# A change to a kernel

A Trainium2 kernel in Tile. Each change is traced through the code before it is run; then its result is given, and at the end why.

## The inputs

The reference program's inputs, by name, type and shape:

~~~text
x: float32 [4, 512, 512]
ctx_1024: float32 [4, 512, 256]
L0_xattn_Wq: float32 [128, 256]
L0_xattn_bq: float32 [128]
L0_xattn_Wk: float32 [128, 256]
L0_xattn_bk: float32 [128]
L0_ffn_ln1_w: float32 [512]
L0_ffn_ln2_w: float32 [512]
L0_ffn_wq: float32 [512, 2048]
L0_ffn_wk: float32 [512, 2048]
L0_ffn_wv: float32 [512, 2048]
L0_ffn_wo: float32 [2048, 512]
L0_ffn_gate_w: float32 [16, 512]
L0_ffn_eg_w: float32 [16, 352, 512]
L0_ffn_eu_w: float32 [16, 352, 512]
L0_ffn_ed_w: float32 [16, 512, 352]
L0_ffn_sg_w: float32 [704, 512]
L0_ffn_su_w: float32 [704, 512]
L0_ffn_sd_w: float32 [512, 704]
~~~

## The kernel

This version passes the check below. Parts that the changes do not touch are left out, as marked.

~~~python
import math
from contextlib import ExitStack
import concourse.bass as bass
import concourse.tile as tile
from concourse import mybir
from concourse.masks import make_identity
from concourse._compat import with_exitstack
F16 = mybir.dt.float16
F32 = mybir.dt.float32
I32 = mybir.dt.int32
U32 = mybir.dt.uint32
AF = mybir.ActivationFunctionType
ALU = mybir.AluOpType
AX = mybir.AxisListType
P = 128
B, S, D = 4, 512, 512
T = B * S
C = D // P
NT = S // P
CC = 256 // P
H, HD = 16, 128
G = 8
HG = H // G
GW = HG * HD
E, K, I = 16, 6, 352
SI = 704
G2 = 2 * I
IP = 3 * P
SR = SI - 5 * P
LB = T // P
CAP = 832
STEPS, DC = (3, 10), 32
CAPS = [CAP - DC * sum(r >= s for s in STEPS) for r in range(E)]
OFFS = [1 + sum(CAPS[:r]) for r in range(E + 1)]
FB = min(CAPS) // P
CUT = FB // 2 * P
CW = CAP - CUT
HB = 64
ON = 60
ROWS = E * T + 1
WS = 256.0
HS = 16.0
VS = 64.0
PS = 4096.0
GS = 8.0
LAG = 1
MLAG = 2
PSC = 1.0 / (HS * WS)
@with_exitstack
def xattn_moe_block_kernel(ctx: ExitStack, tc: tile.TileContext, x, xT, ctxT, wqkx, bqk, ln1, ln2,
                           wqk, wv, wo, gate, ew0, ew1, ed, sgu, sd, out, stop=None):
    nc = tc.nc
    const = ctx.enter_context(tc.tile_pool(name="const", bufs=1))
    hpool = ctx.enter_context(tc.tile_pool(name="hpool", bufs=4))
    dram = ctx.enter_context(tc.tile_pool(name="dram", bufs=1, space=bass.MemoryType.DRAM))
    psum = ctx.enter_context(tc.tile_pool(name="psum", bufs=1, space=bass.MemoryType.PSUM))
    NB = dict(a=3, s=3, w=2)
    def bank(tag, name):
        return psum.tile([P, 512], F32, tag=tag, name=name, bufs=NB[tag])
    pin = tc.keep_in_program_order
    def split(hi, lo, src, scale):
        return (nc.scalar.activation(hi, src, AF.Copy, scale=scale),
                nc.vector.scalar_tensor_tensor(lo, src, scale, hi, ALU.mult, ALU.subtract))
    def split1(hi, lo, src, eng=nc.vector):
        return (nc.scalar.activation(hi, src, AF.Copy),
                eng.tensor_tensor(lo, src, hi, ALU.subtract))
    def mm3(o, terms, start=True, stop=True, hold=None):
        n = len(terms)
        for j, (lh, ll, rh, rl) in enumerate(terms):
            ins = nc.tensor.matmul(o, lh, rh, start=start and j == 0, stop=False)
            if hold and j == 0:
                after(ins, hold)
            nc.tensor.matmul(o, lh, rl, start=False, stop=False)
            ins = nc.tensor.matmul(o, ll, rh, start=False, stop=stop and j == n - 1)
        return ins
    def flip(o, i):
        return nc.sync.dma_start_transpose(out=o, in_=i)
    def after(ins, first):
        tc.add_manual_dep(ins.ins, first.ins.name,
                          mybir.DependencyInfo(mybir.DependencyClass.NoSync, mybir.DependencyReason.DATA),
                          reason="order on the queue")
    mhalf = const.tile([P, NT], F32, name="mhalf")
    nc.vector.memset(mhalf, -0.5)
    def rsqrt(o, v, eps):
        n = o.shape[1]
        nc.vector.tensor_scalar(o, v, eps, None, ALU.add)
        return nc.gpsimd.tensor_tensor(o, o, mhalf[:, :n], ALU.pow)
    ident = const.tile([P, P], F32, name="ident")
    make_identity(nc, ident)
    tri = const.tile([P, P], F32, name="tri")
# ... lines 91 to 93 left out
    causal = const.tile([P, S], F32, name="causal")
    nc.vector.memset(causal, 0.0)
    nc.vector.tensor_scalar(causal[:, S - P:], tri, -1e9, None, ALU.mult)
    su = const.tile([P, P], F16, name="su")
    nc.vector.tensor_copy(su, tri)
    onesm = const.tile([P, P], F16, name="onesm")
    nc.vector.memset(onesm, 1.0)
    ioi = const.tile([P, E], I32, name="ioi")
    nc.gpsimd.iota(ioi, pattern=[[1, E]], base=0, channel_multiplier=0)
    ioe = const.tile([P, E], F32, name="ioe")
    nc.vector.tensor_copy(ioe, ioi)
    kp1 = const.tile([P, K], F32, name="kp1")
    nc.vector.tensor_scalar(kp1, ioe[:, :K], 1.0, None, ALU.add)
    ebase = const.tile([P, E], F32, name="ebase")
    nc.vector.tensor_scalar(ebase, ioe, float(T), 1.0, ALU.mult, ALU.add)
    iopi = const.tile([P, 1], I32, name="iopi")
    nc.gpsimd.iota(iopi, pattern=[[0, 1]], base=0, channel_multiplier=1)
    iop = const.tile([P, 1], F32, name="iop")
    nc.vector.tensor_copy(iop, iopi)
    hid_d = [dram.tile([P, NT, D], F32, name=f"hid_d{b}") for b in range(B)]
    x1_d = [dram.tile([P, NT, D], F32, name=f"x1_d{b}") for b in range(B)]
    wqk_d = [dram.tile([P, 2048], F16, name=f"wqk_d{h}") for h in range(H)]
    wv_d = [dram.tile([P, 8 * GW], F16, name=f"wv_d{g}") for g in range(G)]
    wo_d = [dram.tile([P, 2 * HG * D], F16, name=f"wo_d{g}") for g in range(G)]
    xs_d = dram.tile([ROWS, 2 * D], F16, name="xs_d")
    r_d = [dram.tile([P, NT, D], F32, name=f"r_d{b}") for b in range(B)]
    y_d = dram.tile([OFFS[E], D], F32, name="y_d")
    yo_d = dram.tile([ROWS, D], F32, name="yo_d")
    cw = const.tile([P, B * NT, K], F32, name="cw")
    tid = const.tile([P, B * NT, K], F32, name="tid")
    slot = const.tile([P, B * NT, K], F32, name="slot")
    slotu = const.tile([P, B * NT, K], U32, name="slotu")
    macc = const.tile([P, E], F16, tag="macc", name="macc0", bufs=3)
    nc.vector.memset(macc, 0.0)
    scat = []
    zz = {}
# ... lines 130 to 132 left out
    rp = rctx.enter_context(tc.tile_pool(name="rp", bufs=1, reuse_waits="tile"))
    h2ps = {}
    bctx = ctx.enter_context(ExitStack())
    def bpool(name, bufs=2, stack=None):
        return (stack or bctx).enter_context(tc.tile_pool(name=name, bufs=bufs, reuse_waits="tile"))
    actx = ctx.enter_context(ExitStack())
    ap_ = actx.enter_context(tc.tile_pool(name="ap", bufs=1, side="right", reuse_waits="tile"))
    at_ = actx.enter_context(tc.tile_pool(name="at", bufs=2, side="right", reuse_waits="tile"))
    asm = actx.enter_context(tc.tile_pool(name="asm", bufs=4, side="right", reuse_waits="tile"))
# ... lines 142 to 149 left out
    def feed(b):
        return nc.gpsimd if b > 1 else nc.sync
    def ctx_load(b):
        t = stg.tile([P, 1024], F32, tag="st", name="ct32").rearrange("p (c s) -> p c s", c=CC)
        feed(b).dma_start(t, ctxT[b])
        return t
    zero = causal[:, :S // 2].bitcast(F16)
    def warm(n, first=None):
        ps = bank("w", "warm")
        for _ in range(n):
            ins = nc.tensor.matmul(ps, onesm, zero, start=True, stop=True)
            if first:
                after(ins, first)
    warm(10)
    ct0 = ctx_load(0)
    wx32 = at_.tile([P, 2 * CC * P], F32, tag="f", name="wx32")
    nc.sync.dma_start(wx32, wqkx.rearrange("p a c d -> p (a c d)"))
    wxp = ap_.tile([P, 2, 2 * CC * P], F16, name="wxp")
    split(wxp[:, 0], wxp[:, 1], wx32, WS)
    bx = ap_.tile([P, 2], F32, name="bx")
    nc.sync.dma_start(bx, bqk)
    ln1b = ap_.tile([P, D], F32, name="ln1b")
    early_st, x2s = {}, {}
    def xattn(b):
        ct32 = ctx_load(b) if b else ct0
        def turned(j):
            t = (stg if b else wg).tile([P, 1024], F32, tag="st" if b else "wo", name="xT32")
            feed(b).dma_start(t, xT[b, j])
            return t
        if b == 0:
            xT32 = [turned(j) for j in range(2)]
        xt = (ap_ if b else x2p).tile([P, NT, D], F32, tag="xt" if b else "x2", name=f"xt{b}")
        feed(b).dma_start(xt, x[b].rearrange("(t p) d -> p t d", p=P))
        if b == 0:
            nc.sync.dma_start(ln1b, ln1.partition_broadcast(P))
            for nm, src in (("wqk0", wqk[0]), ("wv0", wv[0])):
                t = vp.tile([P, NT, 2, GW], F16, tag="vt", name=f"{nm}_st")
                early_st[nm] = t.rearrange("p t a d -> p (t a d)").bitcast(F32)
                nc.sync.dma_start(early_st[nm], src)
        ctp = ap_.tile([P, 2, CC, S], F16, tag="lnp", name="ctp")
        for j, ins in enumerate(split(ctp[:, 0], ctp[:, 1], ct32, HS)):
            if b == 1:
                after(ins, zz["calm"][j])
        spare = dict(pm=[(he, "pe3"), (xp, "h2"), (he, "pe3"), (xp, "x1t")],
                     pn=[(hq, "qk0"), (hq, "qk1"), (he, "pn3"), (rp, "h2p")], hh=[(he, "pn3"), (rp, "h2p")])
        spare.update(hu=spare["pm"], qf=spare["pm"])
        used = {}
        def tmp(nm, dt):
            n = 1024 if dt is F16 else S
            if b:
                return at_.tile([P, n], dt, tag="h" if dt is F16 else "f", name=nm)
            i = used[nm] = used.get(nm, -1) + 1
            pool, tag = spare[nm][i % len(spare[nm])]
            return pool.tile([P, n], dt, tag=tag, name=nm, bufs={"h2": 1, "x1t": 1, "h2p": 4}.get(tag))
        def pair(t):
            return t, t[:, :S], t[:, S:]
        def wide(nm):
            return (ap_ if b else ht).tile([P, 2 * C, S], F16, tag=nm if b else "pt", name=f"{nm}{b}")
        lnp = None if b else wide("lnp")
        ptp = wide("ptp")
        rs = asm.tile([P, NT], F32, name="rs4", bufs=2)
        nb = asm.tile([P, NT], F32, name="nb4", bufs=2)
        def stats():
            mv = asm.tile([P, NT, 2], F32, name="mvs", bufs=2)
            for m in range(NT):
                st = asm.tile([P, 6], F32, name="st")
                ins = nc.vector.bn_stats(st, xt[:, m, :])
                if b < 2:
                    after(ins, zz["hh", 0] if b else zz["sm", 0][1])
                nc.vector.bn_aggr(mv[:, m, :], st)
            ins = nc.vector.tensor_scalar(rs, mv[:, :, 1], 1e-5, PS * PS, ALU.add, ALU.mult)
# ... lines 221 to 226 left out
        def center(t):
            nc.gpsimd.tensor_scalar(xt[:, t, :], xt[:, t, :], nb[:, t:t + 1], None, ALU.add)
        def turn(j, t):
            hi, lo = (lnp[:, o + 2 * j:o + 2 * j + 2, :].rearrange("p c s -> p (c s)") for o in (0, C))
            ins = nc.scalar.activation(hi, t, AF.Copy)
            if b == 0:
                after(ins, zz["qf"])
            nc.gpsimd.tensor_tensor(lo, t, hi, ALU.subtract)
        qk = []
        for a in range(2):
            ps = bank("a", f"xq{b}_{a}")
            w0 = [a * CC * P + c * P for c in range(CC)]
            zz["xq"] = mm3(ps, [(wxp[:, 0, w0[c]:w0[c] + P], wxp[:, 1, w0[c]:w0[c] + P],
                      ctp[:, 0, c, :], ctp[:, 1, c, :]) for c in range(CC)],
                hold=zz["xm", 0, 3] if b == 1 and a >= 1 else None)
            t = ap_.tile([P, 2, S], F16, name=f"xqk{a}")
            qf = tmp("qf", F32)
            nc.scalar.activation(t[:, 0], ps, AF.Identity, bias=bx[:, a:a + 1], scale=PSC)
            zz["qf"] = nc.scalar.activation(qf, ps, AF.Identity, bias=bx[:, a:a + 1], scale=PSC)
            nc.vector.tensor_tensor(t[:, 1], qf, t[:, 0], ALU.subtract)
            qk.append(t)
        if b == 0:
            warm(8, zz["xq"])
# ... lines 250 to 254 left out
        for m in range(NT):
# ... lines 256 to 265 left out
            ps = bank("s", f"en{b}_{m}")
            last = mm3(ps, [(qk[0][:, 0, ml], qk[0][:, 1, ml], qk[1][:, 0], qk[1][:, 1])])
            nm = asm.tile([P, 1], F32, name="nm")
            ins = nc.vector.tensor_reduce(nm, ps, AX.X, ALU.max, negate=True)
            if b == 1:
                after(ins, zz["hh", 0])
            pm = tmp("pm", F32)
            sm = asm.tile([P, 1], F32, name="sm")
            nc.scalar.activation(pm, ps, AF.Exp, bias=nm, accum_out=sm)
            rc = asm.tile([P, 1], F32, name="rc")
            nc.vector.reciprocal(rc, sm)
            nc.vector.tensor_scalar(rc, rc, PS, None, ALU.mult)
            pn, hi, lo = pair(tmp("pn", F16))
            zz["sm", b] = split(hi, lo, pm, rc)
            zz["ptp", b] = flip(ptp[:, :, ml], pn)
            yield
        if b == 0:
            stats()
            after(nc.vector.tensor_scalar(ln1b, ln1b, HS, None, ALU.mult), zz["calm"][1])
            for t in range(NT):
                center(t)
            warm(22, last)
        if b < 2:
            x2s[b] = x2p.tile([P, NT, D], F32, tag="x2", name="x2")
        hT[b] = hpool.tile([P, 2 * C, S], F16, tag="hT", name=f"hT{b}")
        for t in range(NT):
            ps = bank("w", f"xm{b}_{t}")
            tl = slice(t * P, (t + 1) * P)
            xv = xt[:, t, :]
            zz["xm", b, t] = mm3(ps, [(lnp[:, c, tl], lnp[:, C + c, tl], ptp[:, c], ptp[:, C + c]) for c in range(C)])
            nc.vector.scalar_tensor_tensor(xv, ps, rs[:, t:t + 1], xv, ALU.mult, ALU.add)
            q = nc.gpsimd if b else nc.sync
            q.dma_start(x1_d[b][:, t, :], xv)
            st = asm.tile([P, 6], F32, name="st")
            nc.vector.bn_stats(st, xv)
            mv = asm.tile([P, 2], F32, name="mv")
            nc.vector.bn_aggr(mv, st)
            r2 = asm.tile([P, 2], F32, name="r2")
            nc.vector.tensor_scalar(r2[:, 0:1], mv[:, 1:2], 1e-5, None, ALU.add)
            nc.vector.tensor_scalar(r2[:, 1:2], mv[:, 1:2], 1.0 + 1e-6, 1e-11, ALU.mult, ALU.add)
            nc.gpsimd.tensor_tensor(r2, r2, mhalf[:, :2], ALU.pow)
            hu = tmp("hu", F32)
            nc.vector.scalar_tensor_tensor(hu, xv, mv[:, 0:1], ln1b, ALU.subtract, ALU.mult)
            yield
            nb = asm.tile([P, 1], F32, name="nb")
            nc.vector.scalar_tensor_tensor(nb, mv[:, 0:1], -1.0, r2[:, 0:1], ALU.mult, ALU.mult)
            hd = x2s[b][:, t] if b < 2 else tmp("hd", F32)
            nc.gpsimd.tensor_scalar(hd, xv, r2[:, 0:1], nb, ALU.mult, ALU.add)
            if b >= 2:
                q.dma_start(hid_d[b][:, t, :], hd)
            if stop == "A":
                nc.sync.dma_start(out[b, tl], hd)
            yield
            hh, hi, lo = pair(tmp("hh", F16))
            zz["hh", b] = split(hi, lo, hu, r2[:, 1:2])[1]
            zz["hT", b] = flip(hT[b][:, :, tl], hh)
            yield
    if stop == "A":
        for b in range(B):
            for _ in xattn(b):
                pass
        return
    bg = [xattn(b) for b in range(B)]
    def step(b, n=1):
        for _ in range(n):
            next(bg[b], None)
    step(0, 99)
    ln2b = const.tile([P, D], F32, name="ln2b")
    nc.sync.dma_start(ln2b, ln2.partition_broadcast(P))
    after(nc.vector.tensor_scalar(ln2b, ln2b, HS, None, ALU.mult), zz["calm"][1])
    zrow = xp.tile([1, D], F32, tag="x1t", name="zrow", bufs=1)
    nc.vector.memset(zrow, 0.0)
    nc.gpsimd.dma_start(y_d[0:1, :], zrow)
    nc.gpsimd.dma_start(yo_d[0:1, :], zrow)
    g32 = const.tile([P, C * E], F32, name="g32")
    nc.sync.dma_start(g32, gate)
    gtp = const.tile([P, 2, C, E], F16, name="gtp")
    gtf = gtp.rearrange("p a c e -> p a (c e)")
    for j, ins in enumerate(split(gtf[:, 0], gtf[:, 1], g32, WS)):
        after(ins, zz["calm"][j])
    step(1, 1 + 2 * NT)
    shx = {}
    def shared_pool():
        actx.close()
        sp = ctx.enter_context(tc.tile_pool(name="sp", bufs=1, side="right", reuse_waits="tile"))
        shx["p"] = ctx.enter_context(tc.tile_pool(name="ac0", bufs=1, side="right", reuse_waits="tile"))
        shw = shx["w"] = sp.tile([P, 2, C * 2 * SI], F16, name="shw")
        sdw = shx["d"] = sp.tile([P, 2, 6 * D], F16, name="sdw")
        for j in range(0, C * 2 * SI, 1024):
            pieces.append((shw[:, :, j:min(j + 1024, C * 2 * SI)], sgu[:, j:min(j + 1024, C * 2 * SI)]))
        for j in range(0, 6 * D, 1024):
            pieces.append((sdw[:, :, j:j + 1024], sd[:, j:j + 1024]))
    held, partner, seen, soon = {}, {}, set(), {}
    def wqk_of(b, h, behind=None):
        return fetch(b, h // HG, wp, "wqk", 1024, wqk[h], wqk_d[h], f"wqk{h}", behind)
    def wv_of(b, g, behind=None):
        return fetch(b, g, wg, "wv", C * GW, wv[g], wv_d[g], f"wv{g}", behind)
    def wo_of(b, g, behind=None):
        return fetch(b, g, wg, "wo", HG * D, wo[g], wo_d[g], f"wo{g}", behind)
    def fetch(b, g, pool, tag, n, src, scr, nm, behind=None):
        if behind and (nm not in seen or nm in soon):
            return
        if held.get(nm, (None,))[0] == (b, g):
            return None if behind else held.pop(nm)[1]
        w = soon.pop(nm, None)
        if w is None:
            w = pool.tile([P, 2, n], F16, tag=tag, name=f"{nm}_{b}")
            if nm in seen:
                ins = nc.scalar.dma_start(w.rearrange("p a n -> p (a n)"), scr)
                if behind:
                    after(ins, behind)
        if behind:
            soon[nm] = w
            return
        if (b, g) in partner:
            held[nm] = partner[b, g], w
        if nm in seen:
            return w
        seen.add(nm)
        first = nm in early_st
        if first:
            st_ = early_st[nm]
        else:
            st_ = stg.tile([P, 1024], F32, tag="st", name=f"{nm}_st")
            q = nc.sync if nm == "wqk1" else nc.gpsimd
            ins = q.dma_start(st_[:, :n], src)
            if nm == "wqk1":
                after(ins, zz["hT", 0])
        for j, ins in enumerate(split(w[:, 0], w[:, 1], st_[:, :n], WS)):
            if first:
                after(ins, zz["nb"] if j else zz["calm"][0])
        ins = (nc.sync if nm == "wqk0" else nc.gpsimd).dma_start(scr, w.rearrange("p a n -> p (a n)"))
        if nm != "wqk0":
            zz["pad"] = ins
        if nm == "wqk0":
            after(ins, zz["ptp", 0])
        return w
    pieces = []
    loaded = []
    def shared_weights():
        if loaded:
            dst, st_ = loaded.pop()
            for ins in split(dst[:, 0], dst[:, 1], st_, WS):
                pin(ins)
            if not pieces:
                nc.vector.tensor_copy(dst[SR:, 0, D:], dst[:SR, 1, D:])
        if pieces:
            dst, src = pieces.pop(0)
            n = src.shape[1]
            st_ = stg.tile([P, 1024], F32, tag="st", name="shst")[:, :n]
            pin(nc.gpsimd.dma_start(st_, src))
            loaded.append((dst, st_))
    mark = const.tile([1, 1], F16, name="mark")
    def pace(src):
        ins = nc.gpsimd.tensor_copy(mark, src)
        if "rrs" in zz:
            after(ins, zz["rrs"])
        for s in scats:
            after(ins, s)
        scats[:] = [ins]
    def scatter(n):
        while scat and n:
            tt, k = scat.pop(0)
            ins = nc.gpsimd.indirect_dma_start(
                out=xs_d, out_offset=bass.IndirectOffsetOnAxis(ap=slotu[:, tt, k:k + 1], axis=0),
                in_=h2ps[tt], in_offset=None)
            tc.declare_no_dep(ins.ins, group="scat", reason="the slots differ")
            tc.add_to_no_dep_group("scat", ins.ins)
            if scats:
                after(ins, scats[0])
            scats.append(ins)
            n -= 1
    scats = []
    def pad_rows(e):
        r = e * T + CAP + 1 - 3 * HB
        dst = xs_d[r:r + 3 * HB, :].rearrange("r d -> (r d)").rearrange("(p a n) -> p a n", p=P, a=2)
        src = causal[:, :S - P].bitcast(F16).unsqueeze(1).to_broadcast([P, 2, 2 * (S - P)])
        after(nc.gpsimd.dma_start(dst, src), zz["pad"])
    def route1(b, x2):
        ms = bsm.tile([P, NT], F32, name="rms")
        for t in range(NT):
            sq = (he.tile([P, D], F16, tag="pe1", name="rsq") if b == B - 1 else
                  xp.tile([P, D], F16, tag="h2", name="rsq", bufs=1))
            nc.scalar.activation(sq, x2[:, t, :], AF.Square, scale=1.0 / math.sqrt(D),
                                 accum_out=ms[:, t:t + 1])
        rr = bsm.tile([P, NT], F32, name="rrs")
        zz["rrs"] = rsqrt(rr, ms, 1e-6)
        h2T[b] = hpool.tile([P, 2 * C, S], F16, tag="hT", name=f"h2T{b}")
        for t in range(NT):
            tt = b * NT + t
            tl = slice(t * P, (t + 1) * P)
            h2 = (he.tile([P, D], F32, tag="pe3", name="h2") if b == B - 1 else
                  xp.tile([P, D], F32, tag="h2", name="h2", bufs=1))
            nc.vector.scalar_tensor_tensor(h2, x2[:, t, :], rr[:, t:t + 1], ln2b, ALU.mult, ALU.mult)
            h2p = h2ps[tt] = rp.tile([P, 2 * D], F16, tag="h2p", name="h2p", bufs=4)
            split1(h2p[:, :D], h2p[:, D:], h2, nc.vector if b == B - 1 else nc.gpsimd)
            zz["flip"] = flip(h2T[b][:, :, tl], h2p)
            if b < B - 1:
                rest.append((b, t, x2))
        if b == B - 1:
            pace(h2p[0:1, D:D + 1])
            for t, x1t in enumerate(x1s):
                after(nc.gpsimd.tensor_tensor(x1t, x1t, x2[:, t, :], ALU.add), scats[0])
                nc.gpsimd.dma_start(r_d[b][:, t, :], x1t)
    x1s = []
    def last_residual(b):
        for t, (pool, tag) in enumerate([(he, "pn3"), (he, "pn3"), (xp, "x1t"), (xp, "h2")]):
            x1t = pool.tile([P, D], F32, tag=tag, name="x1t", **({} if pool is he else dict(bufs=1)))
            nc.gpsimd.dma_start(x1t, x1_d[b][:, t, :])
            x1s.append(x1t)
    rest = []
    def rest_step():
        if rest:
            b, t, x2 = rest.pop(0)
            x1t = xp.tile([P, D], F32, tag="x1t", name="x1t", bufs=1)
            ins = nc.gpsimd.dma_start(x1t, x1_d[b][:, t, :])
            for s in scats[-1:]:
                after(ins, s)
            nc.gpsimd.tensor_tensor(x1t, x1t, x2[:, t, :], ALU.add)
            nc.gpsimd.dma_start(r_d[b][:, t, :], x1t)
    def route2(b):
        lg = bank("s", f"lg{b}")
        for t in range(NT):
            tl = slice(t * P, (t + 1) * P)
            n = 0
            for c in range(C):
                for a in range(2):
                    for e in range(2):
                        ins = nc.tensor.matmul(lg[:, t * E:(t + 1) * E], h2T[b][:, a * C + c, tl], gtp[:, e, c, :],
                                               start=n == 0, stop=n == 15)
                        if b == B - 1 and n == 0:
                            after(ins, zz["gu"])
                        n += 1
        bs = slice(b * NT, (b + 1) * NT)
        lgv = lg[:, :NT * E].rearrange("p (t e) -> p t e", e=E)
        mx = rp.tile([P, NT], F32, name="gmx", bufs=1)
        nc.vector.tensor_reduce(mx, lgv, AX.X, ALU.max)
        pr = rp.tile([P, NT, E], F32, name="gpr", bufs=1)
        nc.vector.tensor_tensor(pr, lgv, mx.unsqueeze(2).to_broadcast([P, NT, E]), ALU.subtract)
        zz["exp"] = nc.scalar.activation(pr, pr, AF.Exp, scale=PSC)
        sm = rp.tile([P, NT], F32, name="gsm", bufs=1)
        nc.vector.tensor_reduce(sm, pr, AX.X, ALU.add)
        rc = rp.tile([P, NT], F32, name="grc", bufs=1)
        nc.vector.reciprocal(rc, sm)
        nc.vector.tensor_tensor(pr, pr, rc.unsqueeze(2).to_broadcast([P, NT, E]), ALU.mult)
        v8 = rp.tile([P, NT, 8], F32, name="v8", bufs=1)
        i8 = rp.tile([P, NT, 8], U32, name="i8", bufs=1)
# ... lines 513 to 515 left out
        sv = rp.tile([P, NT], F32, name="gsv", bufs=1)
        nc.vector.tensor_reduce(sv, v8[:, :, :K], AX.X, ALU.add)
        rv = rp.tile([P, NT], F32, name="grv", bufs=1)
        nc.vector.reciprocal(rv, sv)
        ix = rp.tile([P, NT, K], F32, name="ix", bufs=1)
        nc.vector.tensor_copy(ix, i8[:, :, :K])
        oh = rp.tile([P, NT * K, E], F32, name="oh", bufs=1)
# ... lines 523 to 525 left out
        mf = rp.tile([P, NT, E], F32, name="mf", bufs=1)
        nc.vector.tensor_reduce(mf, oh.rearrange("p (t k) e -> p t e k", k=K), AX.X, ALU.add)
        mm = rp.tile([P, NT, E], F16, name="mm", bufs=1)
        nc.vector.tensor_copy(mm, mf)
        cs = mf
        for sft in (1, 2, 4, 8):
            nx = rp.tile([P, NT, E], F32, name="rcs", bufs=2)
# ... lines 533 to 537 left out
        zz[b] = oh, mm, cs, pr
    def route3(b):
# ... lines 540 to 543 left out
        for t in range(NT):
            o = rk[:, t * E:(t + 1) * E]
            ins = nc.tensor.matmul(o, su, mm[:, t, :], start=True, stop=False)
            if b == B - 1:
                after(ins, zz["gu"])
            nc.tensor.matmul(o, onesm, macc, start=False, stop=True)
            m2 = const.tile([P, E], F16, tag="macc", name=f"macc{b}_{t}", bufs=3)
            nc.gpsimd.tensor_tensor(m2, macc, mm[:, t, :], ALU.add)
            macc = m2
        rb = rp.tile([P, NT, E], F32, name="rb", bufs=1)
# ... lines 554 to 556 left out
        w4 = rp.tile([P, NT * K, E], F32, name="w4", bufs=1)
# ... lines 558 to 568 left out
        for t in range(NT):
            for k in range(K):
                scat.append((b * NT + t, k))
    vts, aos, qks, pts = {}, {}, {}, {}
    def values(b, g):
        hb = hT[b]
        wvt = wv_of(b, g).rearrange("p a (c d) -> p a c d", c=C)
        vt = vts[b, g] = vp.tile([P, NT, 2, GW], F16, tag="vt", name="vt")
        for t2 in range(0, NT, 2):
# ... lines 578 to 580 left out
            for t in range(t2, t2 + 2):
                tl = slice(t * P, (t + 1) * P)
                mm3(ps[:, t - t2], [(hb[:, c, tl], hb[:, C + c, tl], wvt[:, 0, c], wvt[:, 1, c])
                                    for c in range(C)])
            split(vt[:, t2:t2 + 2, 0], vt[:, t2:t2 + 2, 1], ps, VS * PSC)
    def queries(b, h):
        hb = hT[b]
        wt = wqk_of(b, h).rearrange("p l (a c d) -> p l a c d", a=2, c=C)
        qk = qks[b, h] = []
        pss = [bank("a", f"qk{b}_{h}_{a}") for a in range(2)]
        w = S // 2 if b == h == 0 else S
        for j in range(0, S, w):
# ... lines 593 to 597 left out
        for a, ps in enumerate(pss):
            t = hq.tile([P, 2, S], F16, tag=f"qk{a}", name=f"qkt{a}")
            zz["qk"] = split(t[:, 0], t[:, 1], ps, PSC * (4.0 / math.sqrt(HD) if a == 0 else 0.25))[0]
            qk.append(t)
    def scores(b, h):
        qk = qks[b, h]
        pt = pts[b, h] = ht.tile([P, 2 * NT, S], F16, tag="pt", name="pt")
        for t in range(NT):
# ... lines 606 to 611 left out
            if t == 0:
                low, ps = ps[:, P:], ps[:, :P]
            nc.tensor.matmul(ps[:, :w], qk[0][:, 0, tl], qk[1][:, 0, :w], start=True, stop=False)
            nc.tensor.matmul(ps[:, :w], qk[0][:, 0, tl], qk[1][:, 1, :w], start=False, stop=False)
            nc.tensor.matmul(ps[:, :w], qk[0][:, 1, tl], qk[1][:, 0, :w], start=False, stop=True)
            nm = bsm.tile([P, 1], F32, name="bnm")
            pe = he.tile([P, w], F32, tag=f"pe{t}", name=f"pe{t}")
            nc.vector.tensor_tensor_reduce(pe, ps[:, :w], causal[:, S - w:], -1.0, 3e38, ALU.add, ALU.min, nm)
            sm = bsm.tile([P, 1], F32, name="bsum")
            nc.scalar.activation(pe, pe, AF.Exp, bias=nm, scale=-1.0, accum_out=sm)
            rc = bsm.tile([P, 1], F32, name="brc")
            nc.vector.reciprocal(rc, sm)
            nc.vector.tensor_scalar(rc, rc, PS, None, ALU.mult)
            pn = he.tile([P, 2 * w], F16, tag=f"pn{t}", name=f"pn{t}")
            pv = pn.rearrange("p (k a q) -> p k a q", a=2, q=P)
            split(pv[:, :, 0], pv[:, :, 1], pe.rearrange("p (k q) -> p k q", q=P), rc)
            flip(pt[:, :2 * (t + 1), tl], pn)
    def attend(b, h):
        g, hh = divmod(h, HG)
        vt, pt = vts[b, g], pts[b, h]
        if hh == 0:
            aos[b, g] = vp.tile([P, HG, 2, S], F16, name="ao")
        ao = aos[b, g]
        pv = bank("w", f"av{b}_{h}")
        hl = slice(hh * HD, (hh + 1) * HD)
        for k in range(NT):
            mm3(pv[:, k * P:], [(vt[:, k, 0, hl], vt[:, k, 1, hl], pt[:, 2 * k, k * P:],
                                 pt[:, 2 * k + 1, k * P:])], start=k == 0, stop=k == NT - 1)
        zz["ao"] = split(ao[:, hh, 0], ao[:, hh, 1], pv, 1.0 / PS)[0]
    def project(b, g):
        if b not in x2s:
            x2s[b] = x2p.tile([P, NT, D], F32, tag="x2", name="x2")
            nc.gpsimd.dma_start(x2s[b], hid_d[b])
        ao, x2 = aos[b, g], x2s[b]
        wot = wo_of(b, g).rearrange("p a (c d) -> p a c d", c=HG)
        for t in range(NT):
            tl = slice(t * P, (t + 1) * P)
            ps = bank("w", f"wo{b}_{g}_{t}")
            mm3(ps, [(ao[:, j, 0, tl], ao[:, j, 1, tl], wot[:, 0, j], wot[:, 1, j]) for j in range(HG)])
            nc.vector.scalar_tensor_tensor(x2[:, t, :], ps, 1.0 / (VS * WS), x2[:, t, :], ALU.mult, ALU.add)
    accs = {}
    def residual(b):
        if b not in accs:
            pool = hpool if b else shx["p"]
            accs[b] = pool.tile([P, NT, D], F32, tag="hT", name=f"acc{b}")
            nc.sync.dma_start(accs[b], r_d[b])
        return accs[b]
    def gate_up(b, hid, tmp):
        shw = shx["w"]
        hs = []
        for ic in range(6):
            R = P if ic < 5 else SR
            if ic % 3 == 0:
                hs.append(hid().rearrange("p (i a s) -> p i a s", i=3, a=2))
            h = hs[-1][:, ic % 3]
            def proj(ps, a):
                o0 = ic * 8 * P + a * C * P
                zz["gu"] = mm3(ps, [(shw[:, 0, o0 + c * P:o0 + (c + 1) * P], shw[:, 1, o0 + c * P:o0 + (c + 1) * P],
                          h2T[b][:, c], h2T[b][:, C + c]) for c in range(C)])
# ... lines 671 to 685 left out
    def store(tt, acc):
        nc.sync.dma_start(out[tt // NT, (tt % NT) * P:(tt % NT + 1) * P, :], acc)
    def shared_down(b, hs, last=False, tick=lambda src: None):
        sdw = shx["d"]
# ... lines 690 to 700 left out
            tick(acc[0:1, t, 0:1])
    early = gate_up(0, lambda: ht.tile([P, 2 * NT, S], F16, tag="pt", name="hs0").rearrange("p k s -> p (k s)")[:, :6 * S],
                    lambda: stg.tile([P, 1024], F32, tag="st", name="sg0")[:, :S])
    NH = B * H
    path = [(0, 0), (0, 1)]
    for b in range(0, B, 2):
        path += [(b + i, g) for g in range(2, G) for i in range(2)]
        path += [(b + i, g) for g in range(2) for i in range(1, 3) if b + i < B]
    partner.update((p, q) for p, q in zip(path, path[1:]) if p[1] == q[1])
    heads = [(b, g * HG + j) for b, g in path for j in range(HG)]
    ends = [max(i for i, (b, _) in enumerate(heads) if b == j) + LAG + 1 for j in range(B)]
    opened = set()
    left = {b: G for b in range(B)}
    agenda = {}
    ready = []
    bring = iter([j for j in range(2, B) for _ in range(5 * NT + 1)])
    for n in range(NH + LAG + 1):
        if n < NH:
            b, h = heads[n]
            if b not in opened:
                opened.add(b)
                step(b, 99)
                if b == B - 1:
                    shared_pool()
            parts = [queries(b, h)]
            if h % HG == 0:
                parts.append(values(b, h // HG))
            if n == 0:
                parts.reverse()
                for p in parts:
                    next(p)
            for p in parts:
                for _ in p:
                    pass
            if n + HG < NH:
                b, h = heads[n + HG]
                wqk_of(b, h, zz["qk"])
                if h % HG == 0:
                    wv_of(b, h // HG, zz["qk"])
        m = n - LAG
        if n == NH:
            last_residual(B - 1)
        if n >= NH:
            for ic in range(3 * (n - NH), 3 * (n - NH) + 3):
                hs0 = next(early)
                if scat:
                    pace(hs0[ic // 3][0:1, ic % 3, 0, 0:1])
                    scatter(-(-len(scat) // (6 - ic)))
        if ready:
            b, g = ready.pop()
            project(b, g)
            left[b] -= 1
            if not left[b]:
                route1(b, x2s[b])
                agenda[n + 2] = agenda[n + 3] = b
                if stop == "B":
                    nc.sync.dma_start(out[b].rearrange("(t p) d -> p t d", p=P), x2s[b])
        if n < NH:
            scores(*heads[n])
        if 0 <= m < NH:
            b, h = heads[m]
            attend(b, h)
            if h % HG == HG - 1:
                ready.append((b, h // HG))
                wo_of(b, h // HG, zz["ao"])
        if n in agenda and n < NH:
            b = agenda[n]
            if n + 1 in agenda:
                route2(b)
            else:
                route3(b)
        if m > 0 and (rest or scat):
            pace(aos[heads[m - 1][0], heads[m - 1][1] // HG][0:1, heads[m - 1][1] % HG, 1, 0:1])
        rest_step()
        if scat and n < NH:
            scatter(-(-len(scat) // (min(x for x in ends if x > n) - n + (4 if n > NH - 3 else 0))))
        shared_weights()
        if H // 2 <= n < H // 2 + E:
            pad_rows(n - H // 2)
        if n < 6:
# ... lines 781 to 788 left out
    st2 = ctx.enter_context(tc.tile_pool(name="st2", bufs=2, side="right", reuse_waits="tile"))
    def up(b):
        return gate_up(b, lambda: st2.tile([P, 6 * S], F16, name="hs"), lambda: st2.tile([P, S], F32, name="sgt"))
    def drip(n, src):
        if scat:
            pace(src)
            scatter(n)
# ... lines 796 to 803 left out
    cnt = const.tile([P, E], F32, name="cnt")
    nc.vector.tensor_copy(cnt, cps[:, :E])
    key = rp.tile([P, E], F32, tag="gmx", name="key", bufs=1)
    nc.vector.scalar_tensor_tensor(key, cnt, float(E), ioe, ALU.mult, ALU.subtract)
    sq = rp.tile([P, E, E], F32, tag="w4", name="sq", bufs=1)
    nc.vector.tensor_tensor(sq, key.unsqueeze(1).to_broadcast([P, E, E]),
                            key.unsqueeze(2).to_broadcast([P, E, E]), ALU.is_gt)
    rank = const.tile([P, E], F32, name="rank")
# ... lines 812 to 815 left out
    whof = rp.tile([P, E], F32, tag="gsm", name="whof", bufs=1)
    nc.vector.tensor_reduce(whof, sq, AX.X, ALU.add)
    who = const.tile([1, E], I32, name="who")
    nc.vector.tensor_copy(who, whof[0:1, :])
    def shrink(o, r, n, t):
        nc.vector.tensor_scalar(o, r, float(STEPS[0]), float(-DC), ALU.is_ge, ALU.mult)
        for s_ in STEPS[1:]:
            nc.vector.tensor_scalar(t, r, float(s_), float(-DC), ALU.is_ge, ALU.mult)
            nc.vector.tensor_tensor(o, o, t, ALU.add)
        return o
# ... lines 826 to 828 left out
    residual(2)
    after(zz["exp"], zz["silu", 1, 1])
    rctx.close()
    xin = ctx.enter_context(tc.tile_pool(name="xin", bufs=3, reuse_waits="tile"))
    mw = ctx.enter_context(tc.tile_pool(name="mw", bufs=2, reuse_waits="tile"))
    mp = ctx.enter_context(tc.tile_pool(name="mp", bufs=2, reuse_waits="tile"))
    ms1 = ctx.enter_context(tc.tile_pool(name="ms1", bufs=1, reuse_waits="tile"))
    GA = G2 - HB
    NA = C * GA
    def part(dsts, src, n, order=None):
        st_ = mw.tile([P, IP * 4], F32, tag="est", name="est", bufs=3)
        src(st_[:, :n])
        o = 0
        for hi, lo in dsts:
            w = math.prod(hi.shape[1:])
            v = st_[:, o:o + w]
            if len(hi.shape) == 3:
                v = v.rearrange("p (a b) -> p a b", a=hi.shape[1])
            for j, ins in enumerate(split(hi, lo, v, WS)):
                if order == 0:
                    pin(ins)
                elif order == 1:
                    after(ins, zz["acc", 2] if j else zz["hs", 2][0])
            o += w
    def weights(load, order=None):
        wt = mw.tile([P, 2, NA], F16, name="wt")
        wb = mw.tile([P, C, 2, HB], F16, name="wb")
        dt = mw.tile([P, 2, 3 * D], F16, name="dt")
        for j in range(2):
            cl, ca = slice(j * 2, j * 2 + 2), slice(j * 2 * GA, (j + 1) * 2 * GA)
            part([(wt[:, 0, ca], wt[:, 1, ca]), (wb[:, cl, 0], wb[:, cl, 1])],
                 lambda o, j=j: load(o, (ew0, ew1)[j]), 2 * G2, order)
        part([(dt[:, 0], dt[:, 1])], lambda o: load(o, ed), 3 * D, order)
        return wt, wb, dt
    here = {}
    def seat(r):
        here[r] = nc.values_load(who[0:1, r:r + 1], engines=[mybir.EngineType.SP], min_val=0, max_val=E - 1)
    def ranked_weights(r):
        def load(dst, src):
            nc.sync.dma_start(dst, src[bass.ds(here[r] * P, P), :])
        return weights(load, r)
    NL = LB - FB
    thr = ms1.tile([P, NL], F32, name="thr")
    after(nc.vector.tensor_scalar(thr, ioe[:, FB:], float(P), None, ALU.mult), zz["hs", 1][1])
    cape, ct = (ms1.tile([P, E], F32, name=nm) for nm in ("cape", "capt"))
    nc.vector.tensor_scalar(cape, shrink(cape, rank, E, ct), float(CAP), None, ALU.add)
    gt = ms1.tile([P, E, NL], F32, name="gt")
# ... lines 876 to 878 left out
    mt = ms1.tile([P, E], F32, name="mt")
    nc.vector.tensor_reduce(mt, gt, AX.X, ALU.add)
    cs = mt
    for sft in (1, 2, 4, 8):
        nx = ms1.tile([P, E], F32, name=f"cs{sft}")
# ... lines 884 to 886 left out
    tot = ms1.tile([1, 1], I32, name="tot")
    nc.vector.tensor_copy(tot, cs[0:1, E - 1:E])
    fl = ms1.tile([P, E], F32, name="fl")
    nc.vector.tensor_scalar(fl, cs, iop, None, ALU.is_le)
    ex = ms1.tile([P, 1], F32, name="ex")
    nc.vector.tensor_reduce(ex, fl, AX.X, ALU.add)
    nc.vector.tensor_tensor(fl, fl, mt, ALU.mult)
    eb = ms1.tile([P, 1], F32, name="eb")
    nc.vector.tensor_reduce(eb, fl, AX.X, ALU.add)
    ri = ms1.tile([P, 1], F32, name="ri")
# ... lines 897 to 900 left out
    def spread(v, base, nm):
        dg = ms1.tile([P, P], F16, tag="dg", name=nm + "d")
        nc.vector.tensor_scalar(dg, ident, v, None, ALU.mult)
        wps = bank("s", nm + "p")
        nc.tensor.matmul(wps[:, :P], onesm, dg, start=True, stop=True)
        wf = ms1.tile([P, P], F32, tag="wf", name=nm + "f")
        nc.vector.tensor_scalar(wf, wps[:, :P], float(P), iop, ALU.mult, ALU.add)
        w = ms1.tile([P, P], U32, name=nm)
        nc.vector.tensor_scalar(w, wf, base, None, ALU.add)
        return w
# ... lines 911 to 913 left out
    def rows_in(e, h):
        lo, n = h * CUT, CAPS[e] - CUT if h else CUT
        t = xts[e, h] = xin.tile([P, 2 * C, n], F16, tag="xT", name="xT")
        flip(t, xs_d[bass.ds(here[e] * T + (1 + lo), n), :])
    seat(0)
    nxt = ranked_weights(0)
# ... lines 920 to 925 left out
    N = B * NT * K
    sf, tf = (v.rearrange("p t k -> p (t k)") for v in (slot, tid))
    rk, lt, rt, yr = (ms1.tile([P, N], F32, name=nm) for nm in ("rkk", "rlt", "rrt", "ryr"))
    yru = ms1.tile([P, B * NT, K], U32, name="yru")
    yrc = ms1.tile([P, B * NT, K], U32, name="yrc")
    nc.vector.scalar_tensor_tensor(rk, tf, -float(T), sf, ALU.mult, ALU.add)
    n = NT * K
    for b in range(B):
        oh = mp.tile([P, CW], F32, tag="sg", name="roh")[:, :n * E].rearrange("p (n e) -> p n e", e=E)
        ts = slice(b * n, (b + 1) * n)
        after(nc.vector.tensor_tensor(oh, tf[:, ts].unsqueeze(2).to_broadcast([P, n, E]),
                                      ioe.unsqueeze(1).to_broadcast([P, n, E]), ALU.is_equal), zz["hs", 1][1])
        nc.vector.tensor_tensor(oh, oh, rank.unsqueeze(1).to_broadcast([P, n, E]), ALU.mult)
# ... lines 939 to 943 left out
    cc = mp.tile([P, CW], F32, tag="sg", name="rcc")[:, :N]
    ct2 = mp.tile([P, CW], F32, tag="hf", name="rct")[:, :N]
# ... lines 946 to 950 left out
    ng, m8 = (ms1.tile([P, B * NT, 8], F32, name=nm) for nm in ("yng", "ym8"))
    after(nc.vector.memset(ng, -1e6), zz["hs", 1][1])
    yv = yr.rearrange("p (t k) -> p t k", k=K)
    nc.vector.tensor_scalar(ng[:, :, :K], yv, -1.0, None, ALU.mult)
# ... lines 955 to 958 left out
    cws = ms1.tile([P, B * NT, K], F32, name="cws")
    for b in range(B):
        eq = mp.tile([P, CW], F32, tag="sg", name="req")[:, :n * K].rearrange("p (t j k) -> p t j k", j=K, k=K)
# ... lines 962 to 966 left out
    RI = (P, P, I - 2 * P)
    pend = []
    count = [0]
    def gate_up_rows(wt, wb, xT, w, half, tick=lambda: None):
# ... lines 971 to 973 left out
        hT = mp.tile([P, 3, 2 * CW], F16, name="hT_e")
        m = w - half
        def cut(ic, R, hf):
            nc.scalar.activation(hT[:R, ic, :w], hf, AF.Copy)
            nc.vector.tensor_tensor(hT[:R, ic, w + half:2 * w], hf[:, :m], hT[:R, ic, :m], ALU.subtract)
            if half:
                nc.vector.tensor_tensor(hT[:R, ic, w:w + half], hf[:, m:], hT[:R, ic, m:w], ALU.subtract)
        for ic in range(2):
# ... lines 982 to 986 left out
            sg = mp.tile([P, CW], F32, name="sg")[:, :w]
            nc.scalar.activation(sg, pg, AF.Silu, scale=PSC)
            hf = mp.tile([P, CW], F32, name="hf")[:, :w]
# ... lines 990 to 1000 left out
        M, Q = P // 2, P // 4
        hf = mp.tile([P, CW], F32, name="hf")[:, :w]
        sa = mp.tile([P, CW], F32, name="sg")[:, :w]
        nc.scalar.activation(sa[M:], pa[:M], AF.Silu, scale=PSC)
        nc.vector.scalar_tensor_tensor(hf[:M], pa[M:], GS * PSC, sa[M:], ALU.mult, ALU.mult)
        sb = mp.tile([P, D], F32, tag="sb", name="sb")[:, :w]
# ... lines 1007 to 1013 left out
    def down_rows(dt, hT, lo, n, ll, put):
        ps = bank("s", f"y{lo}")
        yt = mp.tile([P, D], F32, name="yt")
        if n == P:
            mm3(ps, [(hT[:R, ic, lo:lo + P], hT[:R, ic, ll:ll + P],
                      dt[:R, 0, ic * D:(ic + 1) * D], dt[:R, 1, ic * D:(ic + 1) * D]) for ic, R in enumerate(RI)])
            nc.scalar.activation(yt, ps, AF.Copy, scale=1.0 / (GS * WS))
        else:
            for ic, R in enumerate(RI):
                for a in range(2):
                    nc.tensor.matmul(ps[:2 * n], hT[:R, ic, lo:lo + 2 * n], dt[:R, a, ic * D:(ic + 1) * D],
                                     start=ic == a == 0, stop=ic == 2 and a == 1)
            y2 = mp.tile([P, D], F32, tag="sb", name="y2")
            nc.scalar.activation(y2[:n], ps[n:2 * n], AF.Copy, scale=1.0 / (GS * WS))
            nc.vector.scalar_tensor_tensor(yt[:n], ps[:n], 1.0 / (GS * WS), y2[:n], ALU.mult, ALU.add)
        put(yt[:n])
    def flush(tick=lambda: None):
        while pend:
            down_rows(*pend.pop(0))
            tick()
    def expert(wd, e):
        wt, wb, dt = wd
        def put(r):
            return lambda yt: nc.sync.dma_start(y_d[r:r + yt.shape[0], :], yt)
        for h in range(2):
            w = CAPS[e] - CUT if h else CUT
            half = w % P
            hT = gate_up_rows(wt, wb, xts.pop((e, h)), w, half, tick)
            flush(tick)
            for lo in range(0, w, P):
                pend.append((dt, hT, lo, min(P, w - lo), w + half + lo, put(OFFS[e] + h * CUT + lo)))
            yield
    def extra(o):
        def load(dst, src):
            nc.gpsimd.indirect_dma_start(out=dst, out_offset=None, in_=src,
                                         in_offset=bass.IndirectOffsetOnAxis(ap=wix[:, o:o + 1], axis=0))
        wt, wb, dt = weights(load)
        xg = mp.tile([P, 2 * D], F16, name="xg", bufs=1)
        nc.gpsimd.indirect_dma_start(out=xg, out_offset=None, in_=xs_d,
                                     in_offset=bass.IndirectOffsetOnAxis(ap=xix[:, o:o + 1], axis=0))
        xT = xin.tile([P, 2 * C, P], F16, tag="xT", name="xTo")
        flip(xT, xg)
        hT = gate_up_rows(wt, wb, xT, P, 0)
        def put(yt):
            nc.gpsimd.indirect_dma_start(out=yo_d, out_offset=bass.IndirectOffsetOnAxis(ap=xix[:, o:o + 1], axis=0),
                                         in_=yt, in_offset=None)
# ... lines 1060 to 1064 left out
    def place():
        i = ring["n"] % ring["w"]
        if i == 0:
            ring["t"] = ring["new"]()
        ring["n"] += 1
        return ring["t"][:, i]
    def lookahead(new, w, keep):
        ring.update(n=0, w=w, new=new, keep=keep)
    def gather():
        k, idx, wgt, src, tt = todo.pop(0)
        yg = place()
        nc.gpsimd.indirect_dma_start(out=yg, out_offset=None, in_=src,
                                     in_offset=bass.IndirectOffsetOnAxis(ap=idx[:, tt, k:k + 1], axis=0))
        gathered.append((k, tt, wgt, yg))
        add(ring["keep"])
    def add(keep):
        while len(gathered) > keep:
            k, tt, wgt, yg = gathered.pop(0)
            acc = residual(tt // NT)[:, tt % NT]
            pin(nc.vector.scalar_tensor_tensor(acc, yg, wgt[:, tt, k:k + 1], acc, ALU.mult, ALU.add))
            if k == K - 1 and tt not in late:
                store(tt, acc)
    def gather_all(keep=None):
        while todo:
            gather()
        if keep is not None:
            add(keep)
    def want(k, idx, wgt, src):
        todo.extend((k, idx, wgt, src, tt) for tt in range(B * NT))
    def tick():
        left = ring["steps"]
        ring["steps"] = max(left - 1, 1)
        for _ in range(-(-len(todo) // left)):
            gather()
    lookahead(lambda: st2.tile([P, 3, D], F32, tag="hs", name="yg"), 3, 4)
    ring["steps"] = 1
    for e in range(E):
        wd = nxt
        for h, _ in enumerate(expert(wd, e)):
            if h == 0 and e > E - K:
                gather_all()
                want(e - (E - K) - 1, yrc, cws, y_d[:OFFS[e], :])
# ... lines 1107 to 1114 left out
    lookahead(lambda: xin.tile([P, 3, D], F32, tag="xT", name="yg"), 3, 7)
# ... lines 1116 to 1131 left out
def _pc(a, n):
    return a.reshape(n, 128, -1).transpose(1, 0, 2)
def host_layout(i):
# ... lines 1135 to 1155 left out
    r["ew0"], r["ew1"] = np.concatenate([egu[..., :G2 - 64].reshape(2, E * P, -1),
                                         egu[..., G2 - 64:].reshape(2, E * P, -1)], 2)
    ed = np.pad(g("ed_w").transpose(0, 2, 1), ((0, 0), (0, IP - I), (0, 0)))
    r["ed"] = ed.reshape(E, 3, P, D).transpose(0, 2, 1, 3).reshape(E * P, 3 * D)
    sg, su = (_pc(g(n).T, C) for n in ("sg_w", "su_w"))
    cols = [w[:, :, j * P:(j + 1) * P].reshape(P, C * P) for j in range(5) for w in (sg, su)]
    cols.append(np.concatenate([sg[:, :, 5 * P:], su[:, :, 5 * P:]], 2).reshape(P, C * P))
    r["sgu"] = np.concatenate(cols, 1)
    r["sd"] = _pc(np.pad(g("sd_w").T, ((0, 6 * P - SI), (0, 0))), 6).reshape(P, 6 * D)
    return {k: np.ascontiguousarray(v) for k, v in r.items()}
_OUTS = [((B, S, D), "float32")]
def kernel(**inputs):
# ... lines 1168 to 1174 left out
    for name, a in host_layout(inputs).items():
        arrays[f"in_{name}_dram"] = a
        args.append(nc.dram_tensor(f"in_{name}_dram", a.shape, _mybir.dt.from_np(a.dtype), kind="ExternalInput").ap())
    for i, (shape, dtype) in enumerate(_OUTS):
        dt = _mybir.dt.from_np(_np.dtype(dtype))
        args.append(nc.dram_tensor(f"out_{i}_dram", shape, dt, kind="ExternalOutput").ap())
# ... lines 1181 to 1185 left out
~~~

## The check

Each version is built for the chip and then run in the instruction-level simulator with its race detector on. The run must end, and the outputs must be finite and agree with the reference within bounds. A version can fail by a data race, a semaphore race, a deadlock, NaN or inf, wrong values, a read of memory that it has not written, or a refusal by the build. The simulator fills memory that was never written with NaN and refuses most reads of bytes that still belong to an earlier tile. Tile gives a tile its slot at its first write; tiles of one tag take their slots in the order in which the code first writes them, while other ready work may be reordered; a deadlock over slots is found when the kernel is built.

## Change 1, to the kernel above

~~~diff
--- before.py
+++ after.py
@@ -294,8 +294,8 @@
             xv = xt[:, t, :]
             zz["xm", b, t] = mm3(ps, [(lnp[:, c, tl], lnp[:, C + c, tl], ptp[:, c], ptp[:, C + c]) for c in range(C)])
             nc.vector.scalar_tensor_tensor(xv, ps, rs[:, t:t + 1], xv, ALU.mult, ALU.add)
-            q = nc.gpsimd if b else nc.sync
-            q.dma_start(x1_d[b][:, t, :], xv)
+            if b == 0:
+                nc.sync.dma_start(x1_d[b][:, t, :], xv)
             st = asm.tile([P, 6], F32, name="st")
             nc.vector.bn_stats(st, xv)
             mv = asm.tile([P, 2], F32, name="mv")
@@ -312,12 +312,14 @@
             hd = x2s[b][:, t] if b < 2 else tmp("hd", F32)
             nc.gpsimd.tensor_scalar(hd, xv, r2[:, 0:1], nb, ALU.mult, ALU.add)
             if b >= 2:
-                q.dma_start(hid_d[b][:, t, :], hd)
+                nc.gpsimd.dma_start(hid_d[b][:, t, :], hd)
             if stop == "A":
                 nc.sync.dma_start(out[b, tl], hd)
             yield
             hh, hi, lo = pair(tmp("hh", F16))
-            zz["hh", b] = split(hi, lo, hu, r2[:, 1:2])[1]
+            first, zz["hh", b] = split(hi, lo, hu, r2[:, 1:2])
+            if b:
+                after(nc.scalar.dma_start(x1_d[b][:, t, :], xv), first)
             zz["hT", b] = flip(hT[b][:, :, tl], hh)
             yield
     if stop == "A":
@@ -388,18 +390,22 @@
         else:
             st_ = stg.tile([P, 1024], F32, tag="st", name=f"{nm}_st")
             q = nc.sync if nm == "wqk1" else nc.gpsimd
-            ins = q.dma_start(st_[:, :n], src)
+            zz["pad"] = ins = q.dma_start(st_[:, :n], src)
             if nm == "wqk1":
                 after(ins, zz["hT", 0])
         for j, ins in enumerate(split(w[:, 0], w[:, 1], st_[:, :n], WS)):
             if first:
                 after(ins, zz["nb"] if j else zz["calm"][0])
-        ins = (nc.sync if nm == "wqk0" else nc.gpsimd).dma_start(scr, w.rearrange("p a n -> p (a n)"))
-        if nm != "wqk0":
-            zz["pad"] = ins
         if nm == "wqk0":
-            after(ins, zz["ptp", 0])
+            after(nc.sync.dma_start(scr, w.rearrange("p a n -> p (a n)")), zz["ptp", 0])
+        else:
+            unsaved.append((scr, w))
         return w
+    unsaved = []
+    def save(behind, keep):
+        if len(unsaved) > keep:
+            scr, w = unsaved.pop(0)
+            after(nc.scalar.dma_start(scr, w.rearrange("p a n -> p (a n)")), behind)
     pieces = []
     loaded = []
     def shared_weights():
@@ -732,6 +738,7 @@
             for p in parts:
                 for _ in p:
                     pass
+            save(zz["qk"], len(parts))
             if n + HG < NH:
                 b, h = heads[n + HG]
                 wqk_of(b, h, zz["qk"])
@@ -760,6 +767,7 @@
         if 0 <= m < NH:
             b, h = heads[m]
             attend(b, h)
+            save(zz["ao"], 1)
             if h % HG == HG - 1:
                 ready.append((b, h // HG))
                 wo_of(b, h // HG, zz["ao"])
~~~

### Trace

1. The diff by hunk.
- xattn store: `x1_d[b][:, t, :]` is written on sync only for b == 0 at the old place.
- `hid_d` store: now names `nc.gpsimd`; same queue for b >= 2.
- hh split: both results are kept, and for b >= 1 the `x1_d` store moves to the scalar queue behind the split's activation.
- fetch: `zz["pad"]` becomes the staging load, and the store of w to `scr` is queued in `unsaved` for every name but wqk0. A new `save(behind, keep)` pops one entry if `len(unsaved) > keep`.
- Main loop: `save(zz["qk"], len(parts))` after the projections, and `save(zz["ao"], 1)` after attend. Buffers: `wqk_d`, `wv_d`, `wo_d`, and the wqk, wv and wo tiles.

2. The moved `x1_d` store. Could xv change between the old and new place? After `scalar_tensor_tensor(xv, ...)` the generator only reads xv: bn_stats, hu, hd. `center` runs before it. The store is traced two yields later in the same generator, and its readers (`rest_step`, `last_residual`) are reached only after that batch's `step(b, 99)`. For b = 1, `step(1, 1 + 2 * NT)` stops early, but `step(b, 99)` finishes it on the first head of b = 1. The next batch's xt of tag "xt" must wait on this store as one more reader. `first` is the `nc.scalar.activation` from `split`, so the manual edge is on the scalar queue. The DMA is SBUF to DRAM of equal shapes. This hunk holds.

3. `zz["pad"]`. `pad_rows` starts at n = 8 and issues on gpsimd. Is the last-set entry a gpsimd instruction? Only wqk1 loads on sync, at n = 1; wqk2 and later use gpsimd, so by n = 8 the entry is a gpsimd DMA. The edge stays on one queue.

4. The order of heads. `path` is (0,0), (0,1), then (0,g), (1,g) for g = 2..7, then (1,0), (2,0), (1,1), (2,1), then (2,g), (3,g) for g = 2..7, then (3,0), (3,1). With HG = 2, (0,g) starts at n = 4g - 4 for g >= 2, so (0,7) is n = 24, 25 and (1,7) is n = 26, 27. (1,0) is n = 28, and (2,g) starts at n = 36 + 4(g - 2), so (2,7) is n = 56, 57. `partner` makes (1,g) reuse the tile held from (0,g).

5. `unsaved`, first trips.
- n = 0: wv0 appended (wqk0 stored directly); 1 > 2 false.
- n = 1: [wv0, wqk1], keep 1: wv0 saved.
- n = 2: [wqk1, wqk2, wv1], keep 2: wqk1 saved; after attend, keep 1: wqk2 saved.
- n = 3: [wv1, wqk3]: wv1 saved; project(0,0) appends wo0; after attend wqk3 saved, leaving [wo0].
- n = 4: [wo0, wqk4, wv2]: wo0 saved, then wqk4.
- n = 5: wv2 saved; project(0,1) appends wo1; wqk5 saved, leaving [wo1].
- n = 6: held tiles, nothing new; 1 > 2 and 1 > 1 are false.
- n = 7: project(0,2) appends wo2; wo1 saved after attend.

6. Can a late store keep a tile's slot too long? The wqk, wv and wo pool depths stand in left-out lines. By the trips above, wqk1 is saved at n = 2 and wqk3 at n = 3, each before the second wqk tile after it is fetched. wo1 is saved at n = 7, just after wo2 is fetched, and its save hangs only on an attend that does not read wo2. With two slots per tag nothing circular shows; the depth itself is not printed, so no finding is drawn.

7. Middle trip, g = 4.
- n = 12: [wo3, wqk8, wv4]: wo3, then wqk8 saved.
- n = 13: wqk9 appended, wv4 saved; project(1,3) uses the held wo3, leaving [wqk9].
- n = 15: project(0,4) appends wo4 and wqk9 is saved, leaving [wo4].

The period is four trips, and one wo entry always remains until the next group's wqk and wv push it out.

8. Last trips with new names.
- n = 24: [wo6, wqk14, wv7]: wo6, then wqk14 saved.
- n = 25: wqk15 appended; wv7 saved; [wqk15].
- n = 26: held tiles, none saved; attend of m = 25 makes (0,7) ready.
- n = 27: project(0,7) appends wo7; `save(zz["ao"], 1)` saves wqk15, leaving [wo7].
- n = 28: (1,0) fetches wqk0 and wv0, which are in `seen`, so nothing is appended. `len(parts)` is 2, then keep is 1: 1 > 2 and 1 > 1 are both false.

9. Is wo7 pushed out later? All 16 wqk, 8 wv and 8 wo names are in `seen` by n = 27, and append follows `seen.add(nm)`, which is reached only for a new name. The list stays at length 1. Every keep is at least 1, since `parts` always holds `queries`. No printed call uses keep 0, and the left-out lines are unchanged, while `save` and `unsaved` are names this diff introduces. So `wo_d[7]` is never written; before the diff, fetch stored it at once.

10. Is `wo_d[7]` read? `project(1,7)` at n = 29 takes the held tile, and the prefetch at n = 28 returns on the `held` match. For (2,7), attend of m = 57 runs at n = 58 and calls `wo_of(2, 7, zz["ao"])`. There nm is in `seen`, not in `soon`, and `held` has no entry for wo7, so `nc.scalar.dma_start(w..., scr)` reads `wo_d[7]`. `project(2,7)` at n = 59 then multiplies by it. `wo_d[7]` is a DRAM tile whose only writer was that store.

11. Other names: wqk, wv and wo of g = 0, 1 are saved by n = 7 and reread from n = 26 on; g = 2..6 and wqk14, wqk15, wv7 are saved by n = 27 and reread from n = 34 on. Their reads follow their writes in trace order, so Tile orders them.

12. Forecast: the one certain fault is on every schedule. The last queued weight, wo7, stays in `unsaved`, and the refetch for (2,7) reads DRAM never written. The simulator holds NaN there, so NaN in later outputs would only be the consequence; the builder might also object to a tile with no first write. The read of unwritten memory is met first.

Verdict before the run: it reads memory that it has not written, or goes out of bounds (chance of passing: 3 in 100).

### Result

The version produced NaN or inf.

~~~text
NonfiniteError: wo_d7_134 has 262144 nan elements, 100%
~~~

## Trying a fix

Steps 8 to 10 found this fault. The message's `wo_d7` is `wo_d[7]`, and its 262144 NaN elements are the whole P × 2·HG·D = 128 × 2048 tile. The repair lets the attend save drain `unsaved` once all H + 2·G names are in `seen`.

~~~diff
--- before.py
+++ after.py
@@ -768,5 +768,5 @@
             b, h = heads[m]
             attend(b, h)
-            save(zz["ao"], 1)
+            save(zz["ao"], int(len(seen) < H + 2 * G))
             if h % HG == HG - 1:
                 ready.append((b, h // HG))
~~~

`seen` reaches 32 names at n = 27, where wqk15 is popped. At n = 28 keep is 0 and wo7 is popped, thirty trips before its reread at n = 58. Earlier trips are unchanged. The new store hangs on the attend of head 27, which does not read wo7, and precedes the next wo fetch at n = 30, so a slot deadlock is unlikely. A later fault that the NaN hid is the main risk. Chance of passing: 91 in 100.

The patched version passed the check.

The run confirms that the store issued at n = 28 removes the NaN (the patched version was not run on a chip). The patch cures the fault: wo7 reaches DRAM before its reload. It keeps the deferred scalar-queue stores and adds no order to earlier trips. It gives up only the lag of one entry once all 32 names are seen. A drain placed later in the loop would have to come before the reload at n = 58, and its store would also hold wo7's slot until then, so a later `wo` tile that needs that slot would have to wait for it; this was not run.

## Why change 1 failed

The rule is that a queue drained only while `len(unsaved) > keep`, with keep never 0, holds its last entries for good once appends end. Before the change `fetch` issued each store as it made the weight, so every reload found written data.

A chip would be harmed (not run): the load would fetch whatever that DRAM held, and `project(2, 7)` and, through `held`, `project(3, 7)` would multiply by it.

The trace in hindsight. The cause was right; the kind named differs from the result. Step 9 decided it, and step 10 found the reader.

Step 12 is right that the read of unwritten memory comes before any NaN in later outputs. What is false is the kind in the verdict: the check reports this fault as NaN in the scratch tensor itself, and not as a separate refusal. The doubt of step 12 about the builder is settled: the build let the tile without a writer through.

The recounts of steps 4, 5, 7 and 8 hold. Step 6 rested on pool depths in left-out lines and drew no finding. The trace named no second fault, and the patched version showed none.

To carry over. When a change puts stores into a queue drained only above a threshold, run the queue past its last append and check that every entry still in it is issued before its scratch tensor is read back.
